# A change to a kernel

A Trainium2 kernel in raw Bass. Each change is traced through the code before it is run; then its result is given, and at the end why.

## The inputs

From the reference program:

~~~python
kernel_name = 'mk_hybrid_d2_jaxref_r8_84f127'
~~~

The reference program's inputs, by name, type and shape:

~~~text
L0_attn_a_x: float32 [2, 1024, 128]
L0_attn_a_x_r: float32 [128]
L0_attn_a_x_w: float32 [128]
L0_attn_a_x_k: float32 [128]
L0_attn_a_x_v: float32 [128]
L0_attn_a_x_a: float32 [128]
L0_attn_a_x_b: float32 [128]
L0_attn_a_x_g: float32 [128]
L0_attn_a_W_r: float32 [128, 128]
L0_attn_a_W_w: float32 [128, 128]
L0_attn_a_W_k: float32 [128, 128]
L0_attn_a_W_v: float32 [128, 128]
L0_attn_a_W_a: float32 [128, 128]
L0_attn_a_W_b: float32 [128, 128]
L0_attn_a_W_g: float32 [128, 128]
L0_attn_a_W_o: float32 [128, 128]
L0_attn_a_b_o: float32 [128]
L0_attn_a_gn_w: float32 [128]
L0_attn_a_gn_b: float32 [128]
L0_attn_b_gamma1: float32 [128]
L0_attn_b_beta1: float32 [128]
L0_attn_b_wq: float32 [128, 16, 8]
L0_attn_b_wk: float32 [128, 16, 8]
L0_attn_b_wv: float32 [128, 16, 8]
L0_attn_b_wo: float32 [16, 8, 128]
L0_attn_b_w1: float32 [128, 512]
L0_attn_b_b1: float32 [512]
L0_attn_b_w2: float32 [512, 128]
L0_attn_b_b2: float32 [128]
L0_ffn_W_router: float32 [128, 4]
L0_ffn_W1: float32 [4, 128, 512]
L0_ffn_b1: float32 [4, 512]
L0_ffn_Wo: float32 [512, 128]
L0_ffn_bo: float32 [128]
L0_ffn_ln_gamma: float32 [128]
L0_ffn_ln_beta: float32 [128]
L1_attn_a_Wq: bfloat16 [1024, 128]
L1_attn_a_bq: bfloat16 [1024]
L1_attn_a_Wk: bfloat16 [1024, 128]
L1_attn_a_bk: bfloat16 [1024]
L1_attn_a_Wv: bfloat16 [1024, 128]
L1_attn_a_bv: bfloat16 [1024]
L1_attn_a_Wo: bfloat16 [128, 1024]
L1_attn_a_bo: bfloat16 [128]
L1_attn_b_in_proj_w: float32 [128, 544]
L1_attn_b_conv_k: float32 [4, 1, 544]
L1_attn_b_conv_b: float32 [544]
L1_attn_b_theta: float32 [1, 1, 32, 8, 1]
L1_attn_b_decay_slopes: float32 [28]
L1_attn_b_anchor_slopes: float32 [4]
L1_attn_b_score_scale: float32 [32]
L1_attn_b_deriv_logits: float32 [3]
L1_attn_b_W_re: float32 [8, 8]
L1_attn_b_W_im: float32 [8, 8]
L1_attn_b_norm_scale: float32 [16]
L1_attn_b_out_proj_w: float32 [256, 128]
L1_ffn_Wq: float32 [128, 2560]
L1_ffn_Wkv: float32 [128, 5120]
L1_ffn_Ws: float32 [128, 40]
L1_ffn_Wd: float32 [128, 40]
L1_ffn_Wo: float32 [64, 640]
~~~

## The kernel

This version passes the check below. Parts that the changes do not touch are left out, as marked.

~~~python
from contextlib import ExitStack, contextmanager
import concourse.bass as bass
import numpy as np
from concourse import mybir
F32 = mybir.dt.float32
BF16 = mybir.dt.bfloat16
ALU = mybir.AluOpType
ACT = mybir.ActivationFunctionType
AX = mybir.AxisListType
P = 128
BATCH = 2
SEQ = 1024
TOKENS = BATCH * SEQ
TILES = TOKENS // P
CHUNK = 512
CHUNKS = TOKENS // CHUNK
class Chain:
    def __init__(self, eng, sem):
        self.eng, self.sem, self.n, self.at = eng, sem, 0, 0
# ... lines 20 to 30 left out
        before = self.n
# ... lines 32 to 36 left out
        self.at = 0
class Core:
    def __init__(self, nc, dram, ctx):
        self.nc, self.dram = nc, dram
        self.in_use = []
        sb = lambda name, shape, dt=F32: ctx.enter_context(nc.sbuf_tensor(name, shape, dt))
# ... lines 43 to 46 left out
        self.banks = ctx.enter_context(nc.psum_tensor("banks", [P, 8, CHUNK], F32))
        self.ps = [self.banks[:, i, :] for i in range(8)]
# ... lines 49 to 68 left out
def dve_norm(core, step, src, dst, square, stat, eps, var_ready, rstd_ready, turn):
# ... lines 70 to 72 left out
    step(v.tensor_tensor(dst[:], src[:], core.col(stat[:, 0]), ALU.subtract))
# ... lines 74 to 82 left out
def tile_moments(core, step, src, moments, stat, tiles, eps, var_ready):
# ... lines 84 to 90 left out
    span = slice(tiles[0], tiles[-1] + 1)
    step(v.tensor_scalar(stat[:, 0, span], moments[:, span, 1], eps, None, ALU.add))
    v.reciprocal(stat[:, 0, span], stat[:, 0, span]).then_inc(var_ready, 1)
def act_tile_rstd(core, act, stat, tiles, var_ready, rstd_ready, turn):
    span = slice(tiles[0], tiles[-1] + 1)
# ... lines 96 to 106 left out
def act_copy_transposed(core, act, dst, full, empty, turn=0):
    for g in range(CHUNKS):
        act.wait_ge(full, turn + g + 1)
        core.nc.scalar.copy(dst[:, g * CHUNK:(g + 1) * CHUNK], core.ps[g % 2][:]).then_inc(empty, 1)
# ... lines 111 to 114 left out
        block = core.block(ctx)
# ... lines 116 to 127 left out
def rwkv_stage(core):
# ... lines 129 to 131 left out
    PER = SEQ // STEPS
# ... lines 133 to 135 left out
    BLOCKS = STEPS // BLOCK
# ... lines 137 to 141 left out
    with ExitStack() as ctx:
        sb = lambda name, shape, dt=F32: ctx.enter_context(nc.sbuf_tensor(tag + name, shape, dt))
# ... lines 144 to 163 left out
        inv = sb("inv", [P, CHUNK])
# ... lines 165 to 186 left out
        chunk_of = lambda c: slice(c * CHUNK, (c + 1) * CHUNK)
        tiles_of = lambda c: range(4 * c, 4 * c + 4)
        pieces_of = lambda c: slice(8 * c, 8 * c + 8)
# ... lines 190 to 205 left out
        def group(m):
            at = m % 2 * PER + m // 2 * 4
            return slice(at, at + 4)
        tight = lambda b, c: core.xt[:, c * P:(c + 1) * P] if b else core.xn[:, c, :]
        half_of = lambda h: [2 * b + h for b in range(BATCH)]
        block = core.block(ctx)
# ... lines 212 to 375 left out
        def _(act):
# ... lines 377 to 442 left out
            for h in range(2):
# ... lines 444 to 447 left out
                rows = slice(64 * h, 64 * h + 64)
                nc.scalar.activation(inv[rows], inv[rows], ACT.Sqrt).then_inc(root_ready, 1)
        @block.gpsimd
        def _(pool):
# ... lines 452 to 461 left out
            for q in range(BLOCKS):
                i = q % 2
                pool.wait_ge(kv_ready, q * 4 + 4)
                for s in range(BLOCK):
                    n = q * BLOCK + s
                    before = state[:, 1 - s % 2]
                    for b in range(BATCH):
                        mine = slice(b * PER, (b + 1) * PER)
# ... lines 470 to 493 left out
        def _(dve):
# ... lines 495 to 498 left out
            def normalise(c):
                dve.wait_ge(rstd_ready, c + 1)
                for t in tiles_of(c):
                    ins = v.tensor_scalar(core.xn[:, t, :], core.x[:, t, :], moments[:, t, 0:1], stat[:, 1, t:t + 1], ALU.subtract, ALU.mult)
                ins.then_inc(normed, 1)
            def shift(c):
                dve.wait_ge(xt_copied, c + 1)
                at = c * CHUNK
# ... lines 507 to 509 left out
                step(v.tensor_tensor(diff[:, first:at + CHUNK], core.xt[:, first - 1:at + CHUNK - 1], core.xt[:, first:at + CHUNK], ALU.subtract))
# ... lines 511 to 551 left out
            def times_a(n, b, src):
                mine = slice(b * PER, (b + 1) * PER)
# ... lines 554 to 569 left out
            for q in range(BLOCKS):
                i = q % 2
                for s in range(BLOCK):
                    n = q * BLOCK + s
                    for b in range(BATCH):
                        mine = slice(b * PER, (b + 1) * PER)
# ... lines 576 to 620 left out
            def invert(h):
                rows = slice(64 * h, 64 * h + 64)
# ... lines 623 to 632 left out
            def add_results(h):
                for b, c in enumerate(half_of(h)):
                    dve.wait_ge(res_full, 2 * h + b + 1)
                    tiles = slice(4 * c, 4 * c + 4)
# ... lines 637 to 649 left out
def routed_ffn_stage(core, tag):
    nc, d = core.nc, core.dram
    E, I = 4, 512
# ... lines 653 to 656 left out
    with ExitStack() as ctx:
        sb = lambda name, shape, dt=F32: ctx.enter_context(nc.sbuf_tensor(tag + name, shape, dt))
# ... lines 659 to 670 left out
        xe_t = sb("xe_t", [P, 2, E, CHUNK])
        hidden = sb("hidden", [P, 2, IB, CHUNK])
# ... lines 673 to 685 left out
        chunk_of = lambda c: slice(c * CHUNK, (c + 1) * CHUNK)
        block = core.block(ctx)
# ... lines 688 to 819 left out
        def _(dve):
# ... lines 821 to 824 left out
            def normalise(c):
                dve.wait_ge(rstd_ready, c + 1)
                for t in tiles_of(c):
                    ins = v.tensor_scalar(core.xn[:, t, :], core.x[:, t, :], moments[:, t, 0:1], stat[:, 1, t:t + 1], ALU.subtract, ALU.mult)
                ins.then_inc(normed, 1)
            def split_bias():
                dve.wait_ge(b1_in, PARTS * 16)
                step(v.tensor_copy(b1_parts[:], b1[:]))
                step(v.tensor_tensor(b1_rest[:], b1[:], b1_parts[:], ALU.subtract))
                step.later(v.tensor_copy(b1_parts[GAP:2 * GAP], b1_rest[GAP:2 * GAP]))
                step(v.tensor_copy(b1_parts[2 * GAP:ROWS], b1_rest[2 * GAP:ROWS]))
                step(v.tensor_tensor(b1_rest[2 * GAP:ROWS], b1_rest[2 * GAP:ROWS], b1_parts[2 * GAP:ROWS], ALU.subtract))
                v.tensor_copy(b1_parts[2 * GAP:ROWS], b1_rest[2 * GAP:ROWS]).then_inc(b1_ready, 1)
            def route(c):
# ... lines 839 to 844 left out
                for e in range(1, E):
                    step(v.tensor_tensor(own[:, :, e], own[:, :, e], left[:], ALU.mult))
                    if e + 1 < E:
                        step(v.tensor_tensor(left[:], left[:], own[:, :, e], ALU.subtract))
# ... lines 849 to 861 left out
            def finish(c):
# ... lines 863 to 866 left out
                for t in tiles_of(c):
                    step.later(v.scalar_tensor_tensor(out=y[:, t, :], in0=y[:, t, :], scalar=moments2[:, t, 0:1], in1=gamma[:],
                                                      op0=ALU.subtract, op1=ALU.mult))
# ... lines 870 to 896 left out
def linear_attention_stage(core):
# ... lines 898 to 904 left out
    with ExitStack() as ctx:
        sb = lambda name, shape, dt=F32: ctx.enter_context(nc.sbuf_tensor(tag + name, shape, dt))
# ... lines 907 to 920 left out
        hidden = sb("hidden", [P, 2, FB, CHUNK])
# ... lines 922 to 941 left out
        span = lambda c: slice(4 * c, 4 * c + 4)
        chunk_of = lambda c: slice(c * CHUNK, (c + 1) * CHUNK)
        block = core.block(ctx)
# ... lines 945 to 1165 left out
        def _(dve):
            v = nc.vector
            step = Chain(dve, dve_step)
            def normalise(i, c, dst, src, ready):
                dve.wait_ge(rstd_ready[i], c + 1)
                for t in tiles_of(c):
                    step.later(v.tensor_scalar(dst[:, t, :], src[:, t, :], moments[i][:, t, 0:1], stat[i][:, 1, t:t + 1], ALU.subtract, ALU.mult))
# ... lines 1173 to 1198 left out
                dve.wait_ge(add_ready, c + 1)
                moments_of(2, c, add1, 1e-6)
            def add_bias(c):
                dve.wait_ge(y_full, c + 1)
                for half in range(2):
                    at = 4 * c + 2 * half
                    v.tensor_tensor(y[:, at:at + 2, :], y_ps[:, half * 2 * P:(half + 1) * 2 * P].rearrange("p (t c) -> p t c", c=P),
                                    core.row(b2[:], 2), ALU.add).then_inc(y_ready, 1)
            def add_result(c):
                if c == 0:
                    dve.wait_ge(res_added, CHUNKS)
                for half in range(2):
                    part = slice(4 * c + 2 * half, 4 * c + 2 * half + 2)
                    dve.wait_ge(y_gelu, 2 * c + half + 1)
                    step.later(v.tensor_tensor(core.x[:, part], core.x[:, part], y[:, part], ALU.add))
            def first_norm(c):
                normalise(0, c, core.xn, core.x, xn_ready)
                moments_of(1, c, core.xn, 1e-6)
            def second_norm(c):
                normalise(1, c, ln, core.xn, ln_ready)
            moments_of(0, 0, core.x, 1e-5)
            moments_of(0, 1, core.x, 1e-5)
            first_norm(0)
            second_norm(0)
            first_norm(1)
            second_norm(1)
            moments_of(0, 2, core.x, 1e-5)
            rectify(0)
            moments_of(0, 3, core.x, 1e-5)
            rectify(1)
            first_norm(2)
            second_norm(2)
            mask_sums(0)
            first_norm(3)
            second_norm(3)
            divide(0)
            rectify(2)
            divide(1)
            rectify(3)
            mask_sums(1)
            add_input(0)
            add_input(1)
            divide(2)
            normalise(2, 0, ln, add1, ln2_ready)
            divide(3)
            normalise(2, 1, ln, add1, ln2_ready)
            add_input(2)
            add_input(3)
            normalise(2, 2, ln, add1, ln2_ready)
            add_bias(0)
            normalise(2, 3, ln, add1, ln2_ready)
            add_result(0)
            for c in range(1, CHUNKS):
                add_bias(c)
# ... lines 1253 to 1268 stand in the diff
        self.v = sb("v", [P, self.T, 2, 65])
        self.v_hi, self.v_lo = sb("v_hi", [P, 2, self.T, 2, 65], BF16), sb("v_lo", [P, 2, self.T, 2, 65], BF16)
        self.negmax = sb("negmax", [P, 2])
# ... lines 1272 to 1278 stand in the diff
        self.ones_ready = sem("ones_ready")
        self.s_full = sem("s_full")
        self.max_ready = sem("max_ready")
        self.exp_done = sem("exp_done")
        self.hi_ready = sem("p_hi_ready")
        self.lo_ready = sem("p_lo_ready")
        self.turned = [sem(f"turned{i}") for i in range(2)]
        self.r_turned, self.r_copied = sem("r_turned"), sem("r_copied")
        self.minus_ready, self.r_full, self.r_split = sem("minus_ready"), sem("r_full"), sem("r_split")
        self.av_done = sem("av_done")
        self.recip_ready = sem("recip_ready")
        self.o_ready = sem("o_ready")
        self.v_split_hi = sem("v_split_hi")
        self.v_split = sem("v_split")
    def wait_turned(self, eng, j):
        eng.wait_ge(self.turned[j % 2], 32 * (j // 2 + 1))
    def part(self, t, j, h):
        return t[:, j % 2, self.START[h]:self.START[h] + self.WIDTH[h]]
    def fill(self, pool):
        self.nc.gpsimd.memset(self.v[:, :, :, 64:65], 1.0).then_inc(self.ones_ready, 1)
    def scores(self, pe, j):
        b, t = j // self.T % 2, j % self.T
        if j:
            pe.wait_ge(self.exp_done, 2 * j)
        for half in range(2):
            for h in range(2):
                rows = slice(64 * h, 64 * h + 64)
                ins = self.nc.tensor.matmul(self.core.ps[2 * h + half], self.q[rows, b, t * P:(t + 1) * P],
                                            self.kt[rows, b, half * CHUNK:(half + 1) * CHUNK], start=True, stop=True)
                if half:
                    ins.then_inc(self.s_full, 1)
    def transpose(self, pe, j):
        pe.wait_ge(self.exp_done, 2 * j + 1)
# ... lines 1312 to 1318 stand in the diff
    def subtract(self, pe, j):
        if j == 0:
            pe.wait_ge(self.minus_ready, 1)
        pe.wait_ge(self.r_copied, j + 1)
        self.nc.tensor.matmul(self.home, self.minus[:], self.r_hi[:, j % 2], start=False, stop=True, skip_group_check=True).then_inc(self.r_full, 1)
    def values(self, pe, j, h):
        b = j // self.T % 2
        self.wait_turned(pe, j)
        if h == 0:
            pe.wait_ge(self.r_split, j + 1)
            if j:
                pe.wait_ge(self.o_ready, j)
            if j % self.T == 0:
# ... lines 1332 to 1340 stand in the diff
                hi, lo = self.t_hi[:, j % 2, n], self.t_lo[:, j % 2, n]
            for i, (p, v) in enumerate(((hi, self.v_hi), (hi, self.v_lo), (lo, self.v_hi))):
                ins = self.nc.tensor.matmul(self.sums[:, at:at + 65], p, v[:, b, k, h, :],
                                            start=(k == 0 and i == 0), stop=(k == self.T - 1 and i == 2))
        ins.then_inc(self.av_done, 1)
    def act_minus(self, act):
        self.nc.scalar.activation(self.minus[:], self.core.ident[:], ACT.Copy, scale=-1.0).then_inc(self.minus_ready, 1)
    def act_exp(self, act, j, h):
        act.wait_ge(self.max_ready, 2 * j + h + 1)
        if j >= 2:
            act.wait_ge(self.lo_ready, 2 * (j - 2) + h + 1)
            if h == 0:
                act.wait_ge(self.r_turned, j - 1)
        self.nc.scalar.activation(self.p[:, j % 2, h, :], self.core.banks[:, 2 * h:2 * h + 2, :], ACT.Exp,
                                  bias=self.negmax[:, h:h + 1]).then_inc(self.exp_done, 1)
    def act_hi(self, act, j, h):
        act.wait_ge(self.exp_done, 2 * j + h + 1)
        if j >= 2:
            self.wait_turned(act, j - 2)
        self.nc.scalar.copy(self.part(self.p_hi, j, h), self.p[:, j % 2, h, 0:self.WIDTH[h]]).then_inc(self.hi_ready, 1)
    def act_copy(self, act, j):
        act.wait_ge(self.r_turned, j + 1)
        if j >= 2:
            act.wait_ge(self.av_done, 2 * (j - 2) + 1)
        self.nc.scalar.copy(self.r_hi[:, j % 2], self.home).then_inc(self.r_copied, 1)
    def act_rest(self, act, j):
        act.wait_ge(self.r_full, j + 1)
        self.nc.scalar.copy(self.r_lo[:, j % 2], self.home).then_inc(self.r_split, 1)
    def pool_lo(self, pool, j, h):
        pool.wait_ge(self.hi_ready, 2 * j + h + 1)
        if j >= 2:
            self.wait_turned(pool, j - 2)
        self.nc.gpsimd.tensor_tensor(self.part(self.p_lo, j, h), self.p[:, j % 2, h, 0:self.WIDTH[h]], self.part(self.p_hi, j, h),
                                     ALU.subtract).then_inc(self.lo_ready, 1)
    def turn(self, sp, j, part):
        src, dst, ready = ((self.p_hi, self.t_hi, self.hi_ready), (self.p_lo, self.t_lo, self.lo_ready))[part]
        sp.wait_ge(ready, 2 * j + 2)
        if j >= 2:
            sp.wait_ge(self.av_done, 2 * (j - 2) + 2)
        sp.dma_start(dst[:, j % 2], src[:, j % 2], transpose=True).then_inc(self.turned[j % 2], 16)
    def dve_max(self, dve, j, h):
        dve.wait_ge(self.s_full, 2 * j + h + 1)
        self.nc.vector.tensor_reduce(self.negmax[:, h:h + 1], self.core.banks[:, 2 * h:2 * h + 2, :], AX.XY, ALU.max,
                                     negate=True).then_inc(self.max_ready, 1)
    def dve_route(self, dve, j, kept, added):
        dve.wait_ge(self.av_done, 2 * j + 2)
        at = (j % 2) * 130
        o = self.sums[:, at:at + 130].rearrange("p (h c) -> p h c", h=2)
        self.nc.vector.reciprocal(self.recip[:], o[:, :, 64]).then_inc(self.recip_ready, 1)
        dve.wait_ge(self.recip_ready, j + 1)
        if j >= 2:
            dve.wait_ge(added, j - 1)
        for h in range(2):
            ins = self.nc.vector.scalar_tensor_tensor(out=self.routed[:, j % 2, h], in0=o[:, h, 0:64].unsqueeze(1).to_broadcast([P, 5, 64]),
                                                      scalar=self.recip[:, h:h + 1], in1=kept[:, h].unsqueeze(2).to_broadcast([P, 5, 64]),
                                                      op0=ALU.mult, op1=ALU.mult)
        ins.then_inc(self.o_ready, 1)
    def half(self, i):
        return slice(self.T // 2 * i, self.T // 2 * (i + 1))
    def act_split_values(self, act, unit, i, ready):
        act.wait_ge(*ready)
        act.wait_ge(self.ones_ready, 1)
# ... lines 1403 to 1408 stand in the diff
                                     ALU.subtract).then_inc(self.v_split, 1)
class TransferStream:
    T = SEQ // P
    LAG = 2
    RING = 3
    BY_PE = 3
    BY_DMA = T - BY_PE
    def __init__(self, core, ctx, tag, sums):
        nc = self.nc = core.nc
        self.core = core
        self.sums = core.ps[sums]
        sb = lambda name, shape, dt=F32: ctx.enter_context(nc.sbuf_tensor(tag + name, shape, dt))
        sem = lambda name: core.semaphore(ctx, tag + name)
        self.q, self.kt = sb("q", [P, 2, SEQ]), sb("k_t", [P, 2, SEQ])
        self.v = sb("v", [P, self.T, 2, 65])
        self.v_hi, self.v_lo = sb("v_hi", [P, 2, self.T, 2, 65], BF16), sb("v_lo", [P, 2, self.T, 2, 65], BF16)
        self.negmax = sb("negmax", [P, 2, 2])
        self.p = sb("p", [P, 2, 2, SEQ])
        self.p_hi, self.p_lo = (sb(n, [P, self.RING, 2, self.BY_DMA * P], BF16) for n in ("p_hi", "p_lo"))
        self.t_hi, self.t_lo = (sb(n, [P, self.RING, 2 * self.BY_DMA, P], BF16) for n in ("t_hi", "t_lo"))
        self.u = sb("u", [P, self.RING, 2 * self.BY_PE, P])
        self.u_hi = self.u[:].bitcast(BF16).rearrange("p r g (n two) -> p r g n two", two=2)[:, :, :, :, 1]
        self.u_lo = sb("u_lo", [P, self.RING, 2 * self.BY_PE, P], BF16)
        self.recip = sb("recip", [P, 2])
        self.o = sb("o", [P, 2, self.T, 2, 64])
        self.ones_ready = sem("ones_ready")
        self.s_full = sem("s_full")
        self.max_ready = sem("max_ready")
        self.exp_done = sem("exp_done")
        self.hi_ready = sem("p_hi_ready")
        self.lo_ready = sem("p_lo_ready")
        self.turned = [sem(f"turned{i}") for i in range(self.RING)]
        self.u_full, self.u_copied, self.u_split = sem("u_full"), sem("u_copied"), sem("u_split")
        self.av_done = sem("av_done")
        self.recip_ready = sem("recip_ready")
        self.o_ready = sem("o_ready")
        self.v_split_hi = sem("v_split_hi")
        self.v_split = sem("v_split")
    def pair(self, j, h):
        return 2 * ((2 * j + h) % 3)
    def wait_turned(self, eng, j):
        eng.wait_ge(self.turned[j % self.RING], 32 * (j // self.RING + 1))
    def fill(self, pool):
        self.nc.gpsimd.memset(self.v[:, :, :, 64:65], 1.0).then_inc(self.ones_ready, 1)
    def scores(self, pe, j):
        b, t = j // self.T % 2, j % self.T
        if j:
            pe.wait_ge(self.exp_done, 2 * j - 1)
        if j >= 2:
            pe.wait_ge(self.u_copied, j - 1)
        for half in range(2):
            for h in range(2):
                rows = slice(64 * h, 64 * h + 64)
                ins = self.nc.tensor.matmul(self.core.ps[self.pair(j, h) + half], self.q[rows, b, t * P:(t + 1) * P],
                                            self.kt[rows, b, half * CHUNK:(half + 1) * CHUNK], start=True, stop=True)
# ... lines 1464 to 1474 left out
    def values(self, pe, j):
# ... lines 1476 to 1480 left out
        if j % self.T == 0:
            pe.wait_ge(self.v_split, j // self.T + 1)
        t_hi, t_lo = self.t_hi[:, j % self.RING], self.t_lo[:, j % self.RING]
        u_hi, u_lo = self.u_hi[:, j % self.RING], self.u_lo[:, j % self.RING]
        for h in range(2):
            at = (j % 2) * 130 + h * 65
            for k in range(self.T):
# ... lines 1488 to 1492 left out
                for i, (p, v) in enumerate(((hi, self.v_hi), (hi, self.v_lo), (lo, self.v_hi))):
# ... lines 1494 to 1514 left out
    def pool_lo(self, pool, j, h):
# ... lines 1516 to 1518 left out
        self.nc.gpsimd.tensor_tensor(self.p_lo[:, j % self.RING, h, :], self.p[:, j % 2, h, 0:self.BY_DMA * P], self.p_hi[:, j % self.RING, h, :],
                                     ALU.subtract).then_inc(self.lo_ready, 1)
    def pool_split(self, pool, j):
# ... lines 1522 to 1524 left out
        self.nc.gpsimd.tensor_tensor(self.u_lo[:, j % self.RING], self.u[:, j % self.RING], self.u_hi[:, j % self.RING],
                                     ALU.subtract).then_inc(self.u_split, 1)
# ... lines 1527 to 1541 left out
        at = (j % 2) * 130
# ... lines 1543 to 1547 left out
    def act_split_values(self, act, unit, ready):
# ... lines 1549 to 1552 left out
        self.nc.scalar.copy(self.v_hi[:, unit % 2], self.v[:]).then_inc(self.v_split_hi, 1)
    def pool_split_values(self, pool, unit):
        pool.wait_ge(self.v_split_hi, unit + 1)
        self.nc.gpsimd.tensor_tensor(self.v_lo[:, unit % 2], self.v[:], self.v_hi[:, unit % 2], ALU.subtract).then_inc(self.v_split, 1)
def attention_stage(core):
    nc, d = core.nc, core.dram
    PAIRS = 8
    UNITS = PAIRS * BATCH
    tag = "at_"
    with ExitStack() as ctx:
        sb = lambda name, shape, dt=F32: ctx.enter_context(nc.sbuf_tensor(tag + name, shape, dt))
# ... lines 1564 to 1570 left out
        rope = sb("rope", [P, 4, SEQ])
        xt_parts = sb("xt_parts", [P, 3, TOKENS], BF16)
        straight, crossed, swapped = (sb(n, [P, 4, CHUNK]) for n in ("straight", "crossed", "swapped"))
        o_t = sb("o_t", [P, SEQ])
        moments, stat = sb("moments", [P, TILES, 8]), sb("stat", [P, 2, TILES])
        rest = sb("rest", [P, 2, CHUNK])
        hs = TransferStream(core, ctx, tag, sums=6)
        STEPS = UNITS * hs.T
# ... lines 1579 to 1590 left out
        chunk_of = lambda c: slice(c * CHUNK, (c + 1) * CHUNK)
        tiles_of = lambda c: range(4 * c, 4 * c + 4)
        block = core.block(ctx)
        @block.sync
        def _(sp):
# ... lines 1596 to 1601 left out
            def exchange(unit, kind):
                both = slice(2 * kind, 2 * kind + 2)
# ... lines 1604 to 1610 left out
            for j in range(STEPS):
                unit, t = (j - 1) // hs.T, (j - 1) % hs.T
                hs.turn(sp, j, 0)
                if j and t in (1, 3) and unit + 1 < UNITS:
# ... lines 1615 to 1617 left out
        def _(pe):
# ... lines 1619 to 1623 left out
            def project(unit, n, out):
                pair, b = unit // BATCH, unit % BATCH
                if n < 4:
                    at = b * SEQ + n % 2 * CHUNK
                    for i in range(3):
                        ins = nc.tensor.matmul(out, w[:, n // 2, pair * P:(pair + 1) * P], xt_parts[:, i, at:at + CHUNK],
                                               start=(i == 0), stop=(i == 2))
                    ins.then_inc(proj_full, 1)
                else:
                    for t in range(4):
                        at = b * SEQ + (4 * (n - 4) + t) * P
# ... lines 1635 to 1655 left out
            def output(unit, n):
                pair, b = unit // BATCH, unit % BATCH
                if n == 0:
                    pe.wait_ge(straight_ready, min(unit + 3, UNITS) * 4)
# ... lines 1660 to 1664 left out
                if n >= 1:
                    pe.wait_ge(v_ready, min(2 * unit + 4 + min(n, 2), 2 * UNITS))
# ... lines 1667 to 1682 left out
            def for_vector(unit, t):
                if t < 6:
                    if unit + 1 < UNITS:
# ... lines 1686 to 1717 left out
            for n in range(4):
                output(UNITS - 1, n)
        @block.scalar
        def _(act):
# ... lines 1722 to 1741 left out
            def copy_outputs(unit, n):
                act.wait_ge(ot_full, unit * 2 + n + 1)
                nc.scalar.copy(o_t[:, n * CHUNK:(n + 1) * CHUNK], spare).then_inc(ot_ready, 1)
            hs.act_split_values(act, 0, (v_ready, 2))
            for j in range(STEPS):
# ... lines 1747 to 1752 left out
                if j and t == 6 and unit + 1 < UNITS:
# ... lines 1754 to 1758 left out
            for n in range(2):
                copy_outputs(UNITS - 1, n)
        @block.gpsimd
        def _(pool):
# ... lines 1763 to 1766 left out
            def sum_halves(unit, kind):
                both = slice(2 * kind, 2 * kind + 2)
# ... lines 1769 to 1774 left out
            hs.pool_split_values(pool, 0)
            pool.wait_ge(normed, CHUNKS)
            g.tensor_tensor(core.x[:], core.x[:], core.row(bo[:]), ALU.add).then_inc(bo_added, 1)
            for j in range(STEPS):
# ... lines 1779 to 1782 left out
                if unit + 1 < UNITS:
                    if t in (3, 5):
                        sum_halves(unit + 1, (t - 3) // 2)
                    if t == 7:
                        hs.pool_split_values(pool, unit + 1)
        @block.vector
        def _(dve):
# ... lines 1790 to 1793 left out
            def normalise(c):
                dve.wait_ge(rstd_ready, c + 1)
                for t in tiles_of(c):
                    ins = v.tensor_scalar(core.xn[:, t, :], core.x[:, t, :], moments[:, t, 0:1], stat[:, 1, t:t + 1], ALU.subtract, ALU.mult)
                ins.then_inc(normed, 1)
            def rest_of(c):
# ... lines 1800 to 1802 left out
                v.tensor_tensor(rest[:, c % 2], core.ps[4 + c], xt_parts[:, 0, chunk_of(c)], ALU.subtract).then_inc(rest_ready, 1)
            def low_part(c):
                dve.wait_ge(mid_ready, c + 1)
                v.tensor_tensor(xt_parts[:, 2, chunk_of(c)], rest[:, c % 2], xt_parts[:, 1, chunk_of(c)], ALU.subtract).then_inc(lo_ready, 1)
# ... lines 1807 to 1816 left out
            def place_values(unit, n, src):
                pair = unit // BATCH
                if n == 0 and unit:
                    dve.wait_ge(hs.v_split, unit)
# ... lines 1821 to 1860 left out
            for j in range(STEPS):
# ... lines 1862 to 1865 left out
                if t < 4 and unit + 1 < UNITS:
                    rotate(unit + 1, t, spare)
                if t in (4, 5) and unit + 1 < UNITS:
# ... lines 1869 to 1875 left out
            for n in range(2):
                add_outputs(UNITS - 1, n)
def expert_attention_stage(core, tag):
    nc, d = core.nc, core.dram
    H, E, D, TOP = 8, 5, 64, 3
    PAIRS = H // 2
    UNITS = PAIRS * BATCH
    ED = E * D
    ROWS_OUT = (P, P, ED - 2 * P)
    T = SEQ // P
    TOTAL = UNITS * T
    LEAD = T + 3
    EARLY = 6 * T + 4 * (LEAD - T)
    with ExitStack() as ctx:
        sb = lambda name, shape, dt=F32: ctx.enter_context(nc.sbuf_tensor(tag + name, shape, dt))
# ... lines 1891 to 1907 left out
        hs = HeadStream(core, ctx, tag, sums=5)
        STEPS = UNITS * T
# ... lines 1910 to 1943 left out
        def rows_left(pair):
            return slice(0 if pair else 2 * T, 2 * TILES)
        def duels(d):
            return slice((0, 4, 7, 9)[d - 1], (4, 7, 9, 10)[d - 1])
# ... lines 1948 to 1955 left out
        block = core.block(ctx)
# ... lines 1957 to 1970 left out
        def _(pe):
# ... lines 1972 to 2039 left out
            for j in range(STEPS):
                unit, t = j // T, j % T
                turning = t in (2, 6) and unit + 1 < UNITS
                pairs = (first(j + 1) - first(j)) // 2
                finishing = done_in(t) if unit + 1 == UNITS else ()
# ... lines 2045 to 2049 left out
                if t in (3, 7) and unit + 1 < UNITS:
# ... lines 2051 to 2064 left out
                if unit + 1 == UNITS and t > 2:
# ... lines 2066 to 2072 left out
                if unit + 1 == UNITS:
                    hs.subtract(pe, j)
# ... lines 2075 to 2079 left out
                if unit + 1 < UNITS:
                    hs.subtract(pe, j)
# ... lines 2082 to 2093 left out
        def _(act):
            def copy_tokens(c):
                act.wait_ge(xt_full, c + 1)
                nc.scalar.copy(core.xt[:, c * CHUNK:(c + 1) * CHUNK], token_bank(c)).then_inc(xt_copied, 1)
# ... lines 2098 to 2118 left out
            def place(unit, m, src):
                chunk = slice((m // 2) * CHUNK, (m // 2 + 1) * CHUNK)
# ... lines 2121 to 2138 left out
            for j in range(STEPS):
                unit, t = j // T, j % T
                last = j + 1 == STEPS
                finishing = done_in(t) if unit + 1 == UNITS else ()
                if unit + 1 == UNITS:
# ... lines 2144 to 2148 left out
                if unit + 1 < UNITS:
                    hs.act_copy(act, j)
                if t in (2, 6) and unit + 1 < UNITS:
# ... lines 2152 to 2159 left out
                if t == 4 and unit + 1 < UNITS:
# ... lines 2161 to 2167 left out
                for k, tile in done_in(t):
                    place_out(k)
        @block.gpsimd
        def _(pool):
            g = nc.gpsimd
            hs.fill(pool)
            step = Chain(pool, pool_step)
            for e in range(E):
                ins = g.memset(mask[:, :, :, :, e], float(E - 1 - e))
            ins.then_inc(counts_clear, 1)
            def route(j):
                unit, t = j // T, j % T
                tile = unit % BATCH * T + t
                pool.wait_ge(hs.o_ready, j + 1)
                one, two = (hs.routed[:, j % 2, h].rearrange("p e c -> p (e c)") for h in range(2))
                if unit < BATCH:
                    step(g.tensor_tensor(z[:, tile, :], one, two, ALU.add))
                else:
                    step(g.tensor_tensor(z[:, tile, :], z[:, tile, :], one, ALU.add))
                    step(g.tensor_tensor(z[:, tile, :], z[:, tile, :], two, ALU.add))
                pool.sem_inc(z_ready, 1)
            def sum_queries(tile):
                unit, t = tile // T, tile % T
                if t in (0, 4) and unit:
                    pool.wait_ge(qk_full, unit * 4 - 2 + t // 2)
                pool.wait_ge(product_ready, (last_of(tile, 0) + 1) // 2)
                part = q_product[:, tile % 2]
                step(g.tensor_tensor(part[:, :, 0:2], part[:, :, 0:2], part[:, :, 2:4], ALU.add))
                step(g.tensor_tensor(part[:, :, 0], part[:, :, 0], part[:, :, 1], ALU.add))
                g.tensor_tensor(tok[:, 0, t], part[:, :, 0], part[:, :, 4], ALU.add).then_inc(q_ready, 1)
            def count_duels(pair, k):
                count, beat = mask[:, pair, :, rows_left(pair)], ahead[:, pair, :, rows_left(pair)]
                d = k // 2 + 1
                if k == 0:
                    pool.wait_ge(compared, pair + 1)
                if k % 2 == 0:
                    step(g.tensor_tensor(count[:, :, :, d:E], count[:, :, :, d:E], beat[:, :, :, duels(d)], ALU.add))
                else:
                    step(g.tensor_tensor(count[:, :, :, 0:E - d], count[:, :, :, 0:E - d], beat[:, :, :, duels(d)], ALU.subtract))
                if k == 7:
                    pool.sem_inc(counted, 1)
            def keep(pair):
                pool.wait_ge(limited, pair + 1)
                own = gate[:, pair, :, rows_left(pair)]
                g.tensor_tensor(own, own, mask[:, pair, :, rows_left(pair)], ALU.mult).then_inc(chosen, 1)
            for tile in range(T):
                sum_queries(tile)
            pool.wait_ge(counts_clear, 1)
            for pair in range(2):
                for k in range(8):
                    count_duels(pair, k)
            for pair in range(2):
                keep(pair)
            for tile in range(T, LEAD - 1):
                sum_queries(tile)
# ... lines 2223 to 2228 stand in the diff
                    keep(2 + j // 9)
                if j + LEAD - 1 < TOTAL:
                    sum_queries(j + LEAD - 1)
                if j:
                    route(j - 1)
            route(STEPS - 1)
        @block.vector
        def _(dve):
            v = nc.vector
            step = Chain(dve, dve_step)
            def moments_of(c):
                tile_moments(core, step, core.x, moments, stat, range(4 * c, 4 * c + 4), 1e-5, var_ready)
            def normalise(c):
                dve.wait_ge(rstd_ready, c + 1)
                for t in range(4 * c, 4 * c + 4):
                    ins = v.tensor_scalar(core.xn[:, t, :], core.x[:, t, :], moments[:, t, 0:1], stat[:, 1, t:t + 1], ALU.subtract, ALU.mult)
                ins.then_inc(normed, 1)
            def choose_first():
                own, count, behind = (t[:, 0, :, 0:2 * T] for t in (gate, mask, lost.rearrange("p (z w n) e -> p z w n e", z=1, w=2)))
                beat = [b.rearrange("p (w n) e -> p w n e", w=2) for b in beats]
                for e in range(E - 1):
                    step.later(v.tensor_tensor(beat[e], own[:, :, :, e:e + 1].to_broadcast([P, 2, 2 * T, E - 1 - e]), own[:, :, :, e + 1:E],
                                               ALU.is_ge))
                step.wait()
                for e in range(E - 1):
                    step.later(v.tensor_reduce(behind[:, :, :, e], beat[e], AX.X, ALU.add))
                for e in range(E - 1):
                    step(v.tensor_tensor(count[:, :, :, e + 1:E], count[:, :, :, e + 1:E], beat[e], ALU.add))
                step(v.tensor_tensor(count[:, :, :, 0:E - 1], count[:, :, :, 0:E - 1], behind, ALU.subtract))
                step(v.tensor_scalar(count, count, float(TOP), None, ALU.is_lt))
                step(v.tensor_tensor(own, own, count, ALU.mult))
            def compare(pair):
                own, beat = gate[:, pair, :, rows_left(pair)], ahead[:, pair, :, rows_left(pair)]
                for d in range(1, E):
                    ins = v.tensor_tensor(beat[:, :, :, duels(d)], own[:, :, :, 0:E - d], own[:, :, :, d:E], ALU.is_ge)
                ins.then_inc(compared, 1)
            def limit(pair):
                dve.wait_ge(counted, pair + 1)
                count = mask[:, pair, :, rows_left(pair)]
                v.tensor_scalar(count, count, float(TOP), None, ALU.is_lt).then_inc(limited, 1)
            def apply_gates(n, bank):
                tile, kind, _ = kind_of(n)
                dve.wait_ge(proj_full, n + 2)
                if kind == 0 and tile % T == 0 and tile // T in (1, 2, 4, 6):
                    dve.wait_ge(chosen, (1, 2, 4, 6).index(tile // T) + 1)
                if tile >= 2:
                    dve.wait_ge((q_ready, k_ready, v_ready)[kind], tile - 1)
                row = 2 * row_of(tile)
                own = gate[:, tile // (T * BATCH), 1 if kind == 0 else 0, row:row + 2, :]
                src = core.banks[:, bank:bank + 2, 0:ED]
                if kind == 0:
                    v.tensor_tensor(q_product[:, tile % 2], src.rearrange("p h (e c) -> p h e c", e=E),
                                    own.unsqueeze(3).to_broadcast([P, 2, E, D]), ALU.mult).then_inc(product_ready, 1)
                else:
                    v.tensor_tensor((k_product if kind == 1 else v_product)[:, tile % 2], src.rearrange("p h (c e) -> p h c e", e=E),
                                    own.unsqueeze(2).to_broadcast([P, 2, D, E]), ALU.mult).then_inc(product_ready, 1)
            def sum_values(tile):
                if tile % 4 == 0 and tile >= T:
                    dve.wait_ge(hs.v_split, tile // 4 - 1)
# ... lines 2288 to 2304 left out
            normalise(0)
            normalise(1)
            moments_of(2)
            moments_of(3)
            normalise(2)
            normalise(3)
            dve.wait_ge(counts_clear, 1)
            dve.wait_ge(gates_ready, 2)
            choose_first()
            dve.wait_ge(gates_ready, CHUNKS)
            compare(0)
            compare(1)
            for tile in range(T):
                apply_gates(4 * tile, 0)
                if tile:
                    sum_keys(tile - 1)
                apply_gates(4 * tile + 2, 2)
            sum_keys(T - 1)
            compare(2)
            compare(3)
            for h in range(2):
                hs.dve_max(dve, 0, h)
            for tile in range(T):
                n = 4 * T + 2 * tile
                apply_gates(n, 4 + n % 4)
                if tile:
                    sum_values(tile - 1)
                if tile in (4, 6):
                    limit(tile // 2 - 2)
            sum_values(T - 1)
            for tile in range(T, LEAD):
                n = 6 * T + 4 * (tile - T)
                apply_gates(n, 4)
                if tile > T:
                    sum_keys(tile - 1)
                else:
                    for i in range(2):
                        hs.dve_split_values(dve, 0, i)
                apply_gates(n + 2, 6)
            sum_keys(LEAD - 1)
            for j in range(STEPS):
                unit, t = j // T, j % T
                def beside(k):
                    n = first(j) + 2 * k
                    if n < first(j + 1):
                        apply_gates(n, 0 if k == 2 else 6)
                finishing = done_in(t) if unit + 1 == UNITS else ()
                beside(0)
                if j + T < TOTAL:
                    sum_values(j + T)
                if j + 1 < STEPS:
                    hs.dve_max(dve, j + 1, 0)
                beside(1)
                if j + 1 < STEPS:
# ... lines 2359 to 2368 stand in the diff
                if j + LEAD < TOTAL:
                    sum_keys(j + LEAD)
                for k, tile in finishing[0:1]:
                    add_out(k, tile)
                if j in (7, 16):
                    limit(2 + j // 9)
            add_out(*done_in(T - 1)[1])
            route(STEPS - 1)
            for t in (T, T + 1):
                for k, tile in done_in(t):
                    add_out(k, tile)
def ssm_stage(core):
    nc, d = core.nc, core.dram
    K, H = 32, 8
    TAPS = 4
    BLOCKS = 2
    UNITS = BLOCKS * BATCH
    VALUES, GATES, SCORES = 0, 2 * P, 4 * P
    TURN_HI = 6.28125
    TURN_LO = 2 * np.pi - TURN_HI
    ROUND = 1.5 * 2.0 ** 23
    tag = "ss_"
    with ExitStack() as ctx:
        sb = lambda name, shape, dt=F32: ctx.enter_context(nc.sbuf_tensor(tag + name, shape, dt))
        sem = lambda name: core.semaphore(ctx, tag + name)
        w_in, taps = sb("w_in", [P, 4 * P + K]), sb("taps", [P, TAPS, 4 * P + K])
        w_tap = sb("w_tap", [P, TAPS, 4 * P + K])
        xt_pad = sb("xt_pad", [P, BATCH, SEQ + TAPS])
        bias, bias_s = sb("bias", [P, 4]), sb("bias_s", [P, 1])
        theta, turn_bias = sb("theta", [P, BLOCKS]), sb("turn_bias", [P, BLOCKS])
        scale, scaled_bias = sb("scale", [P, 1]), sb("scaled_bias", [P, 1])
        slopes, logits, mix = sb("slopes", [P, 8]), sb("logits", [P, 3]), sb("mix", [P, 8])
        w_rep, norm, head = sb("w_rep", [P, 2, H]), sb("norm", [P, 2]), sb("head", [P, 16])
        w_diag, w_out = sb("w_diag", [P, 2, P]), sb("w_out", [P, BLOCKS, P])
        spread, gather = sb("spread", [P, BLOCKS, P]), sb("gather", [P, BLOCKS, K])
        eps_eye, carry_on = sb("eps_eye", [P, K]), sb("carry_on", [P, P])
        dist, weight, score = sb("dist", [P, CHUNK]), sb("weight", [P, CHUNK]), sb("score", [P, CHUNK])
        den, den2, carry = sb("den", [P, CHUNK]), sb("den2", [P, CHUNK]), sb("carry", [P, 1])
        moments, stat = sb("moments", [P, TILES, 8]), sb("stat", [P, 2, TILES])
        ones, turns = sb("ones", [P, SEQ]), sb("turns", [P, SEQ])
        angle = [sb(f"angle{i}", [P, SEQ]) for i in range(2)]
        value = [sb(f"value{i}", [P, SEQ]) for i in range(2)]
        poly = [sb(f"poly{i}", [P, SEQ]) for i in range(3)]
        cos = [sb(f"cos{n}", [P, SEQ]) for n in range(UNITS)]
        sin = [sb(f"sin{n}", [P, SEQ]) for n in range(UNITS)]
        num = [[sb(f"num{n}{i}", [P, SEQ]) for i in range(2)] for n in range(UNITS)]
        gate = [sb(f"gate{n}", [P, SEQ]) for n in range(UNITS)]
        factor = sb("factor", [P, CHUNK])
        w_loaded, first_taps, other_taps, loads = sem("w_loaded"), sem("first_taps"), sem("other_taps"), sem("loads")
        var_ready, rstd_ready, normed = sem("var_ready"), sem("rstd_ready"), sem("normed")
        xt_full, xt_copied = sem("xt_full"), sem("xt_copied")
        edge_clear, ones_ready, w_ready = sem("edge_clear"), sem("ones_ready"), sem("w_ready")
        bias_ready, diag_ready = sem("bias_ready"), sem("diag_ready")
        small_ready, small_exp, small_ln, mix_ready = sem("small_ready"), sem("small_exp"), sem("small_ln"), sem("mix_ready")
# ... lines 2423 to 2439 left out
        rows = lambda c: slice(K * c, K * (c + 1))
        CONSTS = 15
        block = core.block(ctx)
# ... lines 2443 to 2461 left out
        def _(pe):
# ... lines 2463 to 2470 left out
            def convolve(out, cols, c):
                b, at = c // 2, (c % 2) * CHUNK
                for k in range(TAPS):
                    ins = mm(out, w_tap[:, k, cols], xt_pad[:, b, at + k:at + k + CHUNK], start=(k == 0), stop=(k == TAPS - 1))
                return ins
            def value_half(n, half):
# ... lines 2477 to 2485 left out
                convolve(core.ps[2 * (n % 2) + half], slice(at, at + P), c).then_inc(value_full, 1)
            def scores():
                pe.wait_ge(w_ready, 2)
                pe.wait_ge(xt_copied, CHUNKS)
                for k in range(TAPS):
                    for c in range(CHUNKS):
                        at = (c % 2) * CHUNK + k
                        ins = mm(score_ps[rows(c), :], w_tap[:, k, SCORES:SCORES + K], xt_pad[:, c // 2, at:at + CHUNK],
                                 start=(k == 0), stop=(k == TAPS - 1), tile_position=(0, K * c), skip_group_check=True)
                ins.then_inc(score_full, 1)
            def gates(n):
# ... lines 2497 to 2503 left out
                for half in range(2):
                    ins = convolve(core.ps[2 * (n % 2) + half], slice(at, at + P), 2 * batch_of(n) + half)
                ins.then_inc(gate_full, 1)
            def carry_sums():
                pe.wait_ge(loads, CONSTS * 16)
                pe.wait_ge(sums_ready, 1)
                mm(carry_ps[:, 0:1], carry_on[:], den[:, CHUNK - 1:CHUNK], start=True, stop=True).then_inc(carry_full, 1)
# ... lines 2511 to 2520 left out
            def power(n):
# ... lines 2522 to 2525 left out
                for i, square in enumerate((cos[n], sin[n])):
                    for half in range(2):
                        c = 2 * b + half
                        mm(power_ps[rows(c), :], gather[:, j, :], square[:, half * CHUNK:(half + 1) * CHUNK],
# ... lines 2530 to 2537 left out
            def spread_factor(n):
                pe.wait_ge(spread_used, UNITS + n)
# ... lines 2540 to 2551 left out
            def mixed(n, at):
# ... lines 2553 to 2560 left out
                for half in range(2):
                    for i in range(2):
                        ins = mm(core.ps[2 * at + half], w_diag[:, i, :], num[n][i][:, half * CHUNK:(half + 1) * CHUNK],
# ... lines 2564 to 2613 left out
        def _(act):
            a = nc.scalar
            def copy_tokens(c):
                act.wait_ge(xt_full, c + 1)
                at = TAPS - 1 + (c % 2) * CHUNK
                a.copy(xt_pad[:, c // 2, at:at + CHUNK], core.ps[4 + c % 2][:]).then_inc(xt_copied, 1)
# ... lines 2620 to 2654 left out
            def root(b):
                act.wait_ge(power_inv, b + 1)
                part = slice(2 * K * b, 2 * K * (b + 1))
# ... lines 2658 to 2708 left out
        def _(pool):
# ... lines 2710 to 2718 left out
            scale_by_taps(slice(0, P))
            pool.wait_ge(other_taps, 16)
            scale_by_taps(slice(SCORES, SCORES + K))
            scale_by_taps(slice(P, 2 * P))
# ... lines 2723 to 2726 left out
            scale_by_taps(slice(GATES, GATES + P))
            scale_by_taps(slice(GATES + P, GATES + 2 * P))
# ... lines 2729 to 2738 left out
        def _(dve):
# ... lines 2740 to 2743 left out
            def normalise(c):
                dve.wait_ge(rstd_ready, c + 1)
                for t in tiles_of(c):
                    ins = v.tensor_scalar(core.xn[:, t, :], core.x[:, t, :], moments[:, t, 0:1], stat[:, 1, t:t + 1], ALU.subtract, ALU.mult)
# ... lines 2748 to 2774 left out
            def invert(b):
                dve.wait_ge(power_full, b + 1)
                part = slice(2 * K * b, 2 * K * (b + 1))
                v.reciprocal(factor[part, :], power_ps[part, :]).then_inc(power_inv, 1)
            def apply_gate(n, at):
# ... lines 2780 to 2782 left out
                dve.wait_ge(spread_full, UNITS + n + 1)
# ... lines 2784 to 2790 left out
            def apply_last_factors(half):
                part = slice(half * CHUNK, (half + 1) * CHUNK)
                dve.wait_ge(spread_full, UNITS + BLOCKS + half + 1)
# ... lines 2794 to 2807 left out
            def small_exponents():
# ... lines 2809 to 2811 left out
                step.later(v.tensor_scalar(mix[:, 0:3], logits[:], mix[:, 3:4], None, ALU.subtract))
# ... lines 2813 to 2840 left out
            def sum_scores():
# ... lines 2842 to 2845 left out
                step(v.tensor_tensor_scan(den[:], ones[:, 0:CHUNK], score[:], 0.0, ALU.mult, ALU.add))
# ... lines 2847 to 2889 left out
        core = Core(nc, dram, ctx)
# ... lines 2891 to 2900 left out
def kernel(**inputs):
# ... lines 2902 to 2925 left out
    angle = (freq[:, None] * _np.arange(SEQ, dtype=_np.float32)[None, :]).astype(_np.float32)
# ... lines 2927 to 2930 left out
    half = wkv.shape[1] // 2
# ... lines 2932 to 2950 left out
    at = _np.arange(SEQ, dtype=_np.float32)
    dist = _np.stack([SEQ - 1 - at] * 28 + [at] * 4).reshape(32, 2, CHUNK).transpose(1, 0, 2).reshape(64, CHUNK)
# ... lines 2953 to 2979 left out
    dram["out"] = nc.dram_tensor("out", (BATCH, SEQ, P), _mybir.dt.float32, kind="ExternalOutput").ap()
    program(nc, dram)
    return _run(nc, [arrays], core_ids=[0]).results[0]["out"]
~~~

## The check

Each version is built for the chip and then run in the instruction-level simulator with its race detector on. The run must end, and the outputs must be finite and agree with the reference within bounds. A version can fail by a data race, a semaphore race, a deadlock, NaN or inf, wrong values, a read of memory that it has not written, or a refusal by the build. The simulator fills memory that was never written with NaN and refuses most reads of bytes that still belong to an earlier tile.

## Change 1, to the kernel above

~~~diff
--- before.py
+++ after.py
@@ -1253,16 +1253,16 @@
                 add_result(c)
 class HeadStream:
     T = SEQ // P
-    KEPT = 2
+    KEPT = CHUNK // P
     TURNED = 2 * T - KEPT
-    WIDTH = (SEQ - KEPT * P, SEQ)
-    START = (0, SEQ - KEPT * P)
+    WIDTH = (CHUNK, SEQ)
+    START = (0, CHUNK)
     HOME = 4
     def __init__(self, core, ctx, tag, sums):
         nc = self.nc = core.nc
         self.core = core
         self.sums = core.ps[sums]
-        self.home = core.ps[self.HOME][:, 0:self.KEPT * P]
+        self.home = core.ps[self.HOME]
         sb = lambda name, shape, dt=F32: ctx.enter_context(nc.sbuf_tensor(tag + name, shape, dt))
         sem = lambda name: core.semaphore(ctx, tag + name)
         self.q, self.kt = sb("q", [P, 2, SEQ]), sb("k_t", [P, 2, SEQ])
@@ -1272,7 +1272,7 @@
         self.p = sb("p", [P, 2, 2, SEQ])
         self.p_hi, self.p_lo = (sb(n, [P, 2, self.TURNED * P], BF16) for n in ("p_hi", "p_lo"))
         self.t_hi, self.t_lo = (sb(n, [P, 2, self.TURNED, P], BF16) for n in ("t_hi", "t_lo"))
-        self.r_hi, self.r_lo = (sb(n, [P, 2, self.KEPT * P], BF16) for n in ("r_hi", "r_lo"))
+        self.r_hi, self.r_lo = (sb(n, [P, 2, CHUNK], BF16) for n in ("r_hi", "r_lo"))
         self.minus = sb("minus", [P, P], BF16)
         self.recip = sb("recip", [P, 2])
         self.routed = sb("routed", [P, 2, 2, 5, 64])
@@ -1312,7 +1312,7 @@
         if j:
             pe.wait_ge(self.r_split, j)
         for k in range(self.KEPT):
-            at = self.WIDTH[0] + k * P
+            at = CHUNK + k * P
             ins = self.nc.tensor.matmul(self.home[:, k * P:(k + 1) * P], self.p[:, j % 2, 0, at:at + P], self.core.ident[:],
                                         start=k == 0, stop=k == self.KEPT - 1, is_transpose=True)
         ins.then_inc(self.r_turned, 1)
@@ -1332,9 +1332,8 @@
                 pe.wait_ge(self.v_split, 2 * (j // self.T) + 2)
         at = (j % 2) * 130 + h * 65
         for k in range(self.T):
-            n = k - self.WIDTH[0] // P
-            if h == 0 and n >= 0:
-                block = slice(n * P, (n + 1) * P)
+            if h == 0 and k >= self.KEPT:
+                block = slice((k - self.KEPT) * P, (k - self.KEPT + 1) * P)
                 hi, lo = self.r_hi[:, j % 2, block], self.r_lo[:, j % 2, block]
             else:
                 n = self.START[h] // P + k
@@ -1403,6 +1402,10 @@
         if unit >= 2:
             act.wait_ge(self.av_done, 2 * self.T * (unit - 1))
         self.nc.scalar.copy(self.v_hi[:, unit % 2, self.half(i)], self.v[:, self.half(i)]).then_inc(self.v_split_hi, 1)
+    def pool_split_values(self, pool, unit, i):
+        pool.wait_ge(self.v_split_hi, 2 * unit + i + 1)
+        self.nc.gpsimd.tensor_tensor(self.v_lo[:, unit % 2, self.half(i)], self.v[:, self.half(i)], self.v_hi[:, unit % 2, self.half(i)],
+                                     ALU.subtract).then_inc(self.v_split, 1)
     def dve_split_values(self, dve, unit, i):
         dve.wait_ge(self.v_split_hi, 2 * unit + i + 1)
         self.nc.vector.tensor_tensor(self.v_lo[:, unit % 2, self.half(i)], self.v[:, self.half(i)], self.v_hi[:, unit % 2, self.half(i)],
@@ -2223,6 +2226,10 @@
             for j in range(STEPS):
                 for h in range(2):
                     hs.pool_lo(pool, j, h)
+                if j % T == 0 and j:
+                    hs.pool_split_values(pool, j // T, 1)
+                if j % T == 4 and j // T + 1 < UNITS:
+                    hs.pool_split_values(pool, j // T + 1, 0)
                 if j < 18 and j % 9 < 8:
                     count_duels(2 + j // 9, j % 9)
                 elif j < 18:
@@ -2359,10 +2366,6 @@
                     hs.dve_max(dve, j + 1, 1)
                 if unit + 1 == UNITS and t > 2:
                     add_out(*done_in(t - 1)[1])
-                if t == 0 and unit:
-                    hs.dve_split_values(dve, unit, 1)
-                if t == 4 and unit + 1 < UNITS:
-                    hs.dve_split_values(dve, unit + 1, 0)
                 if j:
                     route(j - 1)
                 beside(2)
~~~

### Trace

**Step 1. Hunks in order.**
- Constants: `KEPT` 2 to 4, `TURNED` 14 to 12, `WIDTH` (768, 1024) to (512, 1024), `START` (0, 768) to (0, 512). `home` grows from columns 0:256 to all 512 columns of bank 4.
- `r_hi`, `r_lo`: free size 2x256 to 2x512 in BF16. `p_hi`, `p_lo`, `t_hi`, `t_lo` shrink through `TURNED`.
- `transpose`: `at = CHUNK + k * P`, with four trips instead of two.
- `values`: the choice between `r_*` and `t_*` is now `k >= self.KEPT`.
- New `pool_split_values(unit, i)`: reads `v`, `v_hi`, writes `v_lo`, waits `v_split_hi`, increments `v_split`.
- Pool loop: calls it at j%8==0 (j>0) and j%8==4.
- Vector loop: the two matching `dve_split_values` calls go. The lead-in pair for unit 0 stays on Vector.

**Step 2. Space.** Each of the four turned tensors goes from 2·14·128·2 = 7168 to 6144 bytes per partition, 4096 saved in all. `r_hi` and `r_lo` go from 1024 to 2048 each, 2048 added. The net is 2048 bytes less, so no allocation limit is approached.

**Step 3. Do the pieces tile the 1024 columns of head 0?** `act_hi` and `pool_lo` take `p[:, j%2, 0, 0:512]` into `part` 0:512. Head 1 takes 0:1024 into 512:1536, and 1536 = 12·128. `transpose` has k = 0..3, so `at` = 512, 640, 768, 896, ending at 1024. No column is missed or taken twice.

**Step 4. Does `values` read them back in the same places?**
- Head 0, k=0: the else branch gives n = 0; k=3 gives n = 3.
- k=4: block 0:128 of `r_hi`, which came from p column 512; k=7: block 384:512, from column 896.
- Head 1: n = 4 + k, so 4..11, with `TURNED` = 12.

The threshold 4 equals `WIDTH[0] // P` = 4. Using `KEPT` as a threshold would be wrong for 2 but agrees here.

**Step 5. Group in bank 4.** The k=0 transpose has `start` and clears the bits of the bank; k=1..3 write fresh fp32 columns, whose bits are clear. The Trainium skill's PSUM page says that an fp32 transpose does set its bits. `subtract` then runs with `start=False` over all 512 columns: lhsT is BF16 [128,128], rhs is `r_hi[:, j%2]` BF16 [128,512], and the output is one 2 KiB bank. It therefore adds -r_hi to all of `home`. 512 columns is exactly the allowed maximum. `act_rest` copies the remainder to `r_lo`.

**Step 6. Reuse of `home` and `r_*`.** At j, `transpose` waits `r_split` >= j, so `act_rest(j-1)` has read the bank. `act_copy(j)` waits `r_turned` >= j+1 and, for j=2, `av_done` >= 1, which is `values(0,0)`, the only reader of `r_*[0]`. `subtract` waits `r_copied` >= j+1; `act_rest` waits `r_full` >= j+1. Thus a wider tensor is under the same guards.

**Step 7. Does anything else hold bank 4, columns 256:512?** In the step loop, `apply_gates(n, 0 if k == 2 else 6)` uses banks 0,1 or 6,7. `dve_max` uses 0..3, `sums` is bank 5. The lead-in uses `4 + n % 4`: n is even, so banks 4,5 or 6,7; tiles T..LEAD-1 use 4,5 and 6,7 across the full `0:ED` = 320 columns. These already overlap old `home` at 0:256, so the first transpose had to be ordered behind them by bank already. The targets for turning tokens and for the output are in lines left out (2045 to 2093, 2121 to 2167); their place in bank 4 cannot be read, and this remains the one open point.

**Step 8. Overwriting `p` of head 0.** PE now reads 512:1024 rather than 768:1024. `act_exp(j,0)` for j=2 waits `lo_ready` >= 1 and `r_turned` >= 1: the first covers Pool's read, and transitively ScalarE's, and the second covers all four transposes, since the increment is on the last.

**Step 9. Are the operands of the new Pool instruction legal and written?** `v` fp32, `v_hi` and `v_lo` BF16, all in SBUF; no PSUM, which GpSimd could not reach. Half 0 is tiles 0:4, half 1 is 4:8. For unit 1, half 0: `v_split_hi` >= 3 is the ScalarE copy of exactly that half, after `act.wait_ge(*ready)` and `ones_ready`. So `v`, its ones column and `v_hi` are all written. Both data inputs come from other engines or, for the ones column, through a semaphore chain, so the page's warning about consecutive Pool instructions on different cores is met.

**Step 10. Is `v_lo[:, unit % 2]` still being read?** Unit 2 rewrites slot 0. The ScalarE copy waits `av_done` >= 16, meaning all of unit 0's `values`; Pool follows it through `v_split_hi` >= 5. Unit 7 waits 96 = 2·8·6 similarly, ending unit 5. Closed for both halves.

**Step 11. Can Vector overwrite `v` while Pool reads it?** Formerly queue neighbours, now two engines. `sum_values` waits `v_split` >= `tile // 4 - 1`. Tile 16 (j=8) waits 3: the third increment is Pool's unit 1, half 0. Tile 20 (j=12) waits 4: unit 1, half 1. Last, tile 60 (j=52) waits 14 = unit 6, half 1, which Pool issues at j=48. Each wait names the half about to be overwritten.

**Step 12. Two engines increment `v_split`: can they mix?** Vector supplies 1 and 2. Pool's first comes at j=4, after `pool_lo(4, h)`, which waits `turned[0]` >= 64. `turn(2)` waited `av_done` >= 2, and `values(0,0)` waited `v_split` >= 2. So increment 3 cannot precede 1 and 2, and everything later is Pool's own ordered completion: the wait `v_split` >= 4 at j=8 needs both Pool halves.

**Step 13. Is there a cycle?**
- Pool j=4 needs v tiles 8..11, which Vector makes at j=0..3 with `v_split` waits of at most 1.
- Pool j=8 needs tiles 12..15, Vector j=4..7, where tile 12 waits 2, already met. `values(8,0)` needs this split, but Pool reaches it after only `pool_lo(8)`, and before `route(7)`.
- Vector at j=8 waits 3 in `sum_values(16)`, supplied at Pool j=4.
- If ScalarE's half 1 copy follows `act_exp(9)`, that needs `lo_ready` of step 7 and `dve_max(9)`. Vector before it needs at most `q_ready` for tile 17, from Pool j=7. None needs Pool work behind the split.
- `keep(2)` at Pool j=8 waits for `limit(2)` at Vector j=7, which needs `counted` >= 3 from Pool j=7.

**Step 14. Pool neighbours and removed waits.** `count_duels` and `sum_queries` touch `mask` and `tok`, disjoint from `v_lo`; each `step` waits on its own semaphore. Vector loses two `v_split_hi` waits; its next instruction, `dve_route(j-1)`, has its own `av_done` wait, and its writes to `v` are covered in step 11. At j=60 no split is issued on Pool (`7 + 1 < 8` is false); the count ends at 2+14 = 16, and the last PE wait, at j=56, is 2·7+2 = 16.

**Step 15. Weighing.** Indexing, accumulation and counts agree. The riskiest new access is Pool's read of `v` beside Vector's rewrite, closed by `dve.wait_ge(hs.v_split, tile // 4 - 1)`. The remaining doubt is an unseen user of the upper half of bank 4. The forecast is a pass.

Verdict before the run: it passes the check (chance of passing: 90 in 100).

### Result

The version passed the check. It also gave the right result on a Trainium2 chip.

## Why change 1 passed

A near version failed with a data race:

~~~text
RaceCondition: Single-core race (core 0)
WRITE(g0_v_lo) without proper synchronization with prior op WRITE(g0_v_lo) which is DVE instruction #2204, but this WRITE is only synchronized with DVE instructions through #2203.
Prior Instruction I-29963 : DVE TensorTensor wait:S[g0_v_split_hi]>=3 out=[dt.bfloat16@g0_v_lo_set+1040:[[2080, 128], [1, 520]]] in=[dt.float32@g0_v_set:[[1040, 128], [1, 520]], dt.bfloat16@g0_v_hi_set+1040:[[2080, 128], [1, 520]]] op=AluOpType.subtract  update:S[g0_v_split]++1
[cut]
~~~

From that version to this one:

~~~diff
--- before.py
+++ after.py
@@ -2367,8 +2367,4 @@
                 if unit + 1 == UNITS and t > 2:
                     add_out(*done_in(t - 1)[1])
-                if t == 0 and unit:
-                    hs.dve_split_values(dve, unit, 1)
-                if t == 4 and unit + 1 < UNITS:
-                    hs.dve_split_values(dve, unit + 1, 0)
                 if j:
                     route(j - 1)
~~~

The place most easily broken is the write of `v_lo`, which this change moves from Vector to Pool. It stays right because each half then has one writer. For the values of units 1 to 7, `hs.pool_split_values(...)` runs at `j % T == 0` and `j % T == 4`, and the two `dve_split_values` calls in Vector's step loop are gone.

The near version kept both. Its message names a Vector subtract waiting `g0_v_split_hi` >= 3 and writing 520 elements at offset 1040. That is slot 1, half 0, so `dve_split_values(dve, unit + 1, 0)` with unit 0. The second write is only ordered after Vector's #2203. It is likely Pool's copy of the same half, since both wait for the same count and neither waits for the other. The deciding rule comes from the message: a rewrite by another engine must be synchronised with the earlier write.

With one writer the counts fit as well. Vector gives `v_split` 1 and 2, and Pool gives 3 to 16. Vector's rewrite of `v` waits `tile // 4 - 1`, which is 3 for tile 16. Slot reuse is held by ScalarE's `act.wait_ge(self.av_done, 2 * self.T * (unit - 1))`, which Pool inherits through `v_split_hi`. Doubled increments would also have let these waits pass early; that effect is not run in isolation.

The trace in hindsight. The deciding steps are 9 to 12: Pool's inputs are ready, its slot is free, `v` is held until read, and `v_split` takes no mixed increments. Step 1 records that the two Vector calls go, and step 14 recounts 2 + 14 = 16 against the last wait of 16. Step 6 is false in one detail: `values(0,0)` is not the only reader of `r_*[0]`, since `subtract(0)` reads `self.r_hi[:, j % 2]` as well. That read is covered too, because `act_rest(0)` waits for `r_full` from `subtract(0)`, and `values(0,0)` waits for `r_split` from `act_rest(0)`, before `av_done` reaches 1. Step 7 rests partly on left-out users of bank 4; the passing run and the right chip result settle that doubt for this version. Step 13 rests on a guessed position of ScalarE's half 1 copy and on the unseen `first`; the run ended, so no cycle exists. Step 14 takes Vector's unseen `route` to be `dve_route` and relies on a partly printed `Chain`.

To carry over. When work moves from one engine to another, check that the old engine's calls are gone for exactly the same units and halves, and recount the shared semaphore from its new mix of incrementing engines.
